# A change to a kernel

A Trainium2 kernel in raw Bass. Each change is traced through the code before it is run; then its result is given, and at the end why.

## The inputs

From the reference program:

~~~python
kernel_name = 'mk_recurrent_d2_jaxref_r4_5d000d'
~~~

The reference program's inputs, by name, type and shape:

~~~text
L0_attn_x: float32 [16, 1024, 256]
L0_attn_Wq: float32 [256, 256]
L0_attn_Wk: float32 [256, 256]
L0_attn_Wv: float32 [256, 256]
L0_attn_Wg: float32 [256, 256]
L0_attn_Wgk1: float32 [256, 16]
L0_attn_Wgk2: float32 [16, 256]
L0_attn_bgk2: float32 [256]
L0_attn_gamma: float32 [256]
L0_attn_beta: float32 [256]
L0_attn_Wout: float32 [256, 256]
L0_ffn_w_gate: float32 [256, 8]
L0_ffn_w_noise: float32 [256, 8]
L0_ffn_Wd: float32 [8, 256, 64]
L0_ffn_bd: float32 [8, 64]
L0_ffn_Wu: float32 [8, 64, 256]
L0_ffn_bu: float32 [8, 256]
L1_attn_Wq: float32 [256, 256]
L1_attn_bq: float32 [256]
L1_attn_Wk: float32 [256, 32]
L1_attn_bk: float32 [32]
L1_attn_Wv: float32 [256, 32]
L1_attn_bv: float32 [32]
L1_attn_Wo: float32 [256, 256]
L1_attn_bo: float32 [256]
L1_ffn_fast_b: float32 [16, 16]
L1_ffn_w_fc: float32 [1024, 256]
L1_ffn_w_proj: float32 [256, 1024]
L1_ffn_u: float32 [1024, 16]
L1_ffn_v: float32 [16, 256]
L1_ffn_gate: float32 []
~~~

## The kernel

This version passes the check below. Parts that the changes do not touch are left out, as marked.

~~~python
from contextlib import ExitStack
import numpy as np
import concourse.bass as bass
from concourse import mybir
F32 = mybir.dt.float32
F32R = mybir.dt.float32r
BF16 = mybir.dt.bfloat16
U32 = mybir.dt.uint32
ALU = mybir.AluOpType
ACT = mybir.ActivationFunctionType
AX = mybir.AxisListType
P = 128
D = 256
KD = D // P
S = 1024
NC = S // P
NG = S // 512
H = 16
DH = D // H
HH = H // 2
E = 8
BN = 64
EB = E * BN
RANK = 16
QB = 64
WIN = 64
HALF = WIN // 2
KW = 192
HID = 1024
MT = HID // P
# ... lines 31 to 33 left out
def build_program(nc, a, out, n_seq):
# ... lines 35 to 38 left out
    def sem(name):
        return ctx.enter_context(nc.semaphore(name))
    x_dram = a["L0_attn_x"].rearrange("b (c p) d -> (b c) p d", p=P)
    out_dram = out.rearrange("b (c p) d -> (b c) p d", p=P)
    ident = sb("ident", [P, P])
# ... lines 44 to 48 left out
    minus_half = sb("minus_half", [P, NC])
# ... lines 50 to 56 left out
    w_z = sb("w_z", [P, KD, D + E])
# ... lines 58 to 61 left out
    bc_gk = sb("bc_gk", [P, D])
# ... lines 63 to 66 left out
    xn = sb("xn", [P, NC, D])
    SH = S + 2 * HALF
    xt2 = sb("xt2", [P, KD, SH])
    xt = xt2[:, :, HALF:HALF + S]
    qt = sb("qt", [P, KD, S])
    k2 = sb("k2", [P, 2, SH])
# ... lines 73 to 78 left out
    logits = sb("logits", [P, NC, E])
# ... lines 80 to 91 left out
    vt = sb("vt", [P, HH, 4, DH])
# ... lines 93 to 105 left out
    ot = sb("ot", [P, 2, P])
# ... lines 107 to 120 left out
    w_kv2 = sb("w_kv2", [P, KD, 2, 2 * DH])
    w_k2r = sb("w_k2r", [P, KD, 2, HH, DH])
# ... lines 123 to 125 left out
    bc_v2 = sb("bc_v2", [P, 2 * DH])
    bc_o2 = sb("bc_o2", [P, D])
    fb_t = sb("fb_t", [RANK, RANK])
    ffn_gate = sb("ffn_gate", [P, 1])
    w_low = sb("w_low", [P, KD, P])
# ... lines 131 to 134 left out
    u_nat = sb("u_nat", [P, MT, RANK])
    u_hi = sb("u_hi", [P, MT, RANK], F32R)
    u_lo = sb("u_lo", [P, MT, RANK])
# ... lines 138 to 152 left out
    pr = xn[:, 0:4, :].rearrange("p c d -> p (c d)").rearrange("p (b h q) -> p b h q", b=2, q=QB)
# ... lines 154 to 164 left out
    z, zact, gk = am_flat.rearrange("p (c d) -> p c d", d=D), xn, attn2
    gk1_t, gk2, v_nat = (am_flat[0:RANK, i * D:(i + 1) * D] for i in range(3))
    cum_mid, first_half, second_half = (am_flat[:, 3 * D + i * P:3 * D + (i + 1) * P] for i in range(3))
# ... lines 168 to 174 stand in the diff
        (w_k[:], a["L0_attn_Wk"].rearrange("(k p) n -> p k n", p=P)),
        (w_q[:], a["L0_attn_Wq"].rearrange("(k p) n -> p k n", p=P)),
        (w_out[:], a["L0_attn_Wout"].rearrange("(k p) n -> p k n", p=P)),
        (w_z[:, :, D:D + E], a["L0_ffn_w_gate"].rearrange("(k p) n -> p k n", p=P)),
        (w_up[:], a["L0_ffn_Wu"].rearrange("(j e) b d -> (e b) j d", e=2)),
        (b_up[0:E, :], a["L0_ffn_bu"]),
        (bc_gk[:], a["L0_attn_bgk2"].partition_broadcast(P)),
# ... lines 182 to 184 left out
        (gk1_t[:], a["L0_attn_Wgk1"].rearrange("n r -> r n")),
        (gk2[:], a["L0_attn_Wgk2"]),
    ]
    loads += [
        (w_q2[:], a["L1_attn_Wq"].rearrange("(k p) n -> p k n", p=P)),
        (w_kv2[:, :, 0, :], a["L1_attn_Wk"].rearrange("(k p) n -> p k n", p=P)),
        (w_kv2[:, :, 1, :], a["L1_attn_Wv"].rearrange("(k p) n -> p k n", p=P)),
        (w_o2[:], a["L1_attn_Wo"].rearrange("(k p) n -> p k n", p=P)),
        (b_q2[:], a["L1_attn_bq"].rearrange("(k p) -> p k", p=P)),
        (bc_v2[:], a["L1_attn_bv"].partition_broadcast(P)),
        (bc_o2[:], a["L1_attn_bo"].partition_broadcast(P)),
# ... lines 196 to 204 stand in the diff
    for k in range(KD):
        loads.append((w_down[:, k, :].rearrange("p (e b) -> p e b", e=E),
                      a["L0_ffn_Wd"][:, k * P:(k + 1) * P, :].rearrange("e p b -> p e b")))
    with nc.Block() as block:
        @block.gpsimd
        def _(pool):
            done = [0]
            def link(ins):
                done[0] += 1
                ins.then_inc(cst, 1)
                pool.wait_ge(cst, done[0])
            def band(tile, width):
                link(nc.gpsimd.affine_select(out=tile, in_=tile, compare_op=ALU.is_ge, fill=BIG, base=0,
                                             pattern=[[1, width]], channel_multiplier=-1))
                link(nc.gpsimd.affine_select(out=tile, in_=tile, compare_op=ALU.is_ge, fill=BIG, base=WIN - 1,
                                             pattern=[[-1, width]], channel_multiplier=1))
            for t in (ident, second_half, same_q, band_or_one, chunk_band, gates, vt,
                      state, xt2, k2, w_low):
# ... lines 223 to 229 stand in the diff
            for base in (0, -QB):
                link(nc.gpsimd.affine_select(out=same_q[:], in_=same_q[:], compare_op=ALU.not_equal, fill=1.0,
                                             base=base, pattern=[[-1, QB]], channel_multiplier=1))
            link(nc.gpsimd.affine_select(out=causal[:], in_=causal[:], compare_op=ALU.is_ge, fill=0.0, base=0,
                                         pattern=[[1, P]], channel_multiplier=-1))
            link(nc.gpsimd.tensor_copy(cum_mid[:], causal[:]))
            link(nc.gpsimd.tensor_scalar(cum_mid[0:QB, :], cum_mid[0:QB, :], -1.0, None, ALU.add))
            link(nc.gpsimd.memset(first_half[QB:P, :], 0.0))
            link(nc.gpsimd.memset(second_half[QB:P, :], 1.0))
            for i, t in enumerate((cum_mid, first_half, second_half)):
                link(nc.gpsimd.tensor_copy(cumulator[:, i, :], t[:]))
            blocks = head_block[:].rearrange("p (h d) -> p h d", d=DH)
            for t, tail in ((blocks, [[0, DH]]), (head_mask[:], [])):
                link(nc.gpsimd.affine_select(out=t, in_=t, compare_op=ALU.is_ge, fill=0.0, base=0,
                                             pattern=[[-DH, HH]] + tail, channel_multiplier=1))
                link(nc.gpsimd.affine_select(out=t, in_=t, compare_op=ALU.is_ge, fill=0.0, base=DH - 1,
                                             pattern=[[DH, HH]] + tail, channel_multiplier=-1))
            for b in range(2):
                link(nc.gpsimd.memset(band_or_one[QB * b:QB * (b + 1), b, :], 1.0))
                rest = slice(QB * (1 - b), QB * (2 - b))
                band(band_or_one[rest, b, :], P)
            link(nc.gpsimd.tensor_scalar(minus_same[:], same_q[:], -1.0, None, ALU.mult))
            band(chunk_band[:], KW)
            for e in range(E):
                link(nc.gpsimd.memset(expert_no[:, e:e + 1], float(e)))
# ... lines 255 to 287 stand in the diff
                link(nc.vector.tensor_scalar(thr[:, 0, 0:n], scale[:], 0.5, None, ALU.mult))
                link(nc.vector.tensor_scalar(thr[:, 1, 0:n], scale[:], -0.5, None, ALU.mult))
                for m in range(n):
                    link(nc.vector.tensor_scalar(ter[:, m, :], nat[:, m, :], thr[:, 1, m:m + 1], None, ALU.is_lt))
                    link(nc.vector.scalar_tensor_tensor(ter[:, m, :], nat[:, m, :], thr[:, 0, m:m + 1],
                                                        ter[:, m, :], ALU.is_gt, ALU.subtract))
            link(nc.vector.reciprocal(rscale[:], scale_fc[:]))
            link(nc.vector.tensor_tensor(u_nat[:], u_nat[:], rscale[:].unsqueeze(2).broadcast_to([P, MT, RANK]),
# ... lines 296 to 317 stand in the diff
                if n >= 4:
                    pe.wait_ge(tern_act, n - 3)
                for j, part in enumerate(parts):
                    mm = nc.tensor.transpose(bank[2 + n % 4][:, j * P:(j + 1) * P], part, ident[:])
                mm.then_inc(tern_pe, 1)
                n += 1
            for k in range(KD):
                for m in range(0, MT, 4):
                    turn([fc_ter[:, m + j, k * P:(k + 1) * P] for j in range(4)])
            for m in range(0, MT, 2):
                turn([pj_ter[:, j % 2, (m + j // 2) * P:(m + j // 2 + 1) * P] for j in range(4)])
            for m in range(0, MT, 4):
                turn([u_st[:, m + j, :] for j in range(4)])
        @block.scalar
        def _(act):
            for b in range(2):
                rest = slice(QB * (1 - b), QB * (2 - b))
                for parity in range(2):
                    nc.scalar.copy(shift[rest, parity, b, :, :],
                                   same_q[rest, :].unsqueeze(1).broadcast_to([QB, H, QB]))
            targets = [fc_t[:, k, m * P:(m + 4) * P] for k in range(KD) for m in range(0, MT, 4)]
# ... lines 339 to 345 stand in the diff
            pool.wait_ge(tern_act, 10)
            nc.gpsimd.memset(gates[:], 0.0).then_inc(tern_clear, 1)
    names = ("xc_ok xtp_ok xt_ok zp_ok z_ok zabs_ok zexp_ok zln_ok gk_ok "
             "top_ok gsel gexp_ok gates_ok gtp_ok gt_ok qkp_ok qk_ok vg_ok kp_ok hp_ok hb_ok tg_ok sg_ok hg_ok ktok_ok "
             "qx_ok at_ok am_ok cum_ok din_ok dout_ok dst_ok vt_ok smid_ok end_ok ds_ok ssum_ok state_ok ot_ok "
             "ots_ok otok_ok o1_ok ost_ok ove_ok ors_ok onorm_ok ogam_ok obet_ok y_ok ytp_ok yt_ok s_ok hgtp_ok "
# ... lines 352 to 356 left out
    s = {n: sem(n) for n in names}
    turn_banks = (0, 3, 0, 3, 0, 3, 0, 7)
    qk_banks = (1, 2, 4, 1, 5, 6, 5, 6)
# ... lines 360 to 366 stand in the diff
              .then_inc(x_in[c], 16)
    def head_stats(dve, c):
        dve.wait_ge(x_in[c], 16)
# ... lines 370 to 374 left out
    def head_rstd(pool):
        pool.wait_ge(s["nst_ok"], 2 * NC)
        nc.gpsimd.tensor_scalar(veps[:], moments[:, :, 1], EPS, None, ALU.add).then_inc(s["nve_ok"], 1)
        pool.wait_ge(s["nve_ok"], 1)
        nc.gpsimd.tensor_tensor(rstd[:], veps[:], minus_half[:], ALU.pow).then_inc(s["nrs_ok"], 1)
    def head_normalise(dve, c):
        if c == 0:
# ... lines 382 to 413 stand in the diff
            head_load(sp, 0)
        @block.vector
        def _(dve):
            for c in range(NC):
                head_stats(dve, c)
            head_moments(dve)
# ... lines 420 to 443 stand in the diff
            @block.sync
            def _(sp):
                sp.wait_ge(out_done, seq * (16 * NC) + 1)
                for c in range(NC):
                    sp.dma_start(x[:, c, :], x_dram[bass.ds(seq * NC + c, 1), :, :].rearrange("o p d -> (o p) d"))\
                      .then_inc(s["xc_ok"], 16)
                sp.wait_ge(s["qx2_ok"], 2 * NC)
                head_load(sp, (seq + 1) % n_seq)
                for c in range(NC):
                    sp.wait_ge(s["y2_ok"], c + 1)
                    sp.dma_start(out_dram[bass.ds(seq * NC + c, 1), :, :].rearrange("o p d -> (o p) d"),
                                 x[:, c, :]).then_inc(out_done, 16)
            @block.gpsimd
            def _(pool):
                def head_queries(src, c, done):
                    for half in range(2):
                        nc.gpsimd.tensor_tensor(
                            qx[:, c % 2, half * HH:(half + 1) * HH, :],
                            src[:, half:half + 1, c * P:(c + 1) * P].broadcast_to([P, HH, P]),
                            head_mask[:].unsqueeze(2).broadcast_to([P, HH, P]), ALU.mult).then_inc(s[done], 1)
                def norm_affine(c):
                    pool.wait_ge(s["ost_ok"], 2 * c + 2)
                    nc.gpsimd.tensor_scalar(o_veps[:], o_mom[:, 1:2], EPS, None, ALU.add).then_inc(s["ove_ok"], 1)
# ... lines 467 to 469 left out
                    nc.gpsimd.tensor_tensor(o_rstd[:], o_veps[:], minus_half[:, 0:1], ALU.pow)\
                      .then_inc(s["ors_ok"], 1)
                    pool.wait_ge(s["onorm_ok"], c + 1)
                    nc.gpsimd.tensor_tensor(o_gam[:], o_norm[:], bc_gamma[:], ALU.mult).then_inc(s["ogam_ok"], 1)
# ... lines 474 to 476 left out
                    nc.gpsimd.tensor_tensor(o_bet[:], o_gam[:], bc_beta[:], ALU.add).then_inc(s["obet_ok"], 1)
# ... lines 478 to 482 left out
                def rstd2(part, lo, hi):
                    pool.wait_ge(s["st2"], 2 * hi)
                    nc.gpsimd.tensor_scalar(veps[:, lo:hi], moments[:, lo:hi, 1], EPS, None, ALU.add)\
                      .then_inc(s["ve2"], 1)
                    pool.wait_ge(s["ve2"], part + 1)
                    nc.gpsimd.tensor_tensor(rstd[:, lo:hi], veps[:, lo:hi], minus_half[:, lo:hi], ALU.pow)\
# ... lines 489 to 493 left out
                for c in range(NC):
# ... lines 495 to 498 left out
                    if c + 1 < NC:
# ... lines 500 to 502 left out
                        nc.gpsimd.tensor_tensor(
                            end_mask[:], decay_state[:, c % 2, 1, :].rearrange("p (h f) -> p h f", h=2),
                            head_block[:].unsqueeze(1).broadcast_to([P, 2, P]), ALU.mult).then_inc(s["end_ok"], 1)
# ... lines 506 to 535 left out
            def _(act):
# ... lines 537 to 584 left out
                for c in range(NC):
# ... lines 586 to 590 left out
                    if c + 1 < NC:
# ... lines 592 to 594 left out
                        nc.scalar.copy(ktok[:], bank[1][:, 0:D]).then_inc(s["ktok_ok"], 1)
# ... lines 596 to 600 left out
                    nc.scalar.copy(hgt[:], bank[2][:].rearrange("p (j t) -> p j t", t=P)).then_inc(s["hgt_ok"], 1)
# ... lines 602 to 604 left out
                    if c:
                        act.wait_ge(s["otok_ok"], c)
                    nc.scalar.copy(ot[:], bank[7][:, 0:D].rearrange("p (k t) -> p k t", k=KD))\
                      .then_inc(s["ots_ok"], 1)
# ... lines 609 to 612 left out
                def chunk_turned(c):
                    act.wait_ge(s["xt2p_ok"], c + 1)
                    nc.scalar.copy(xt[:, :, c * P:(c + 1) * P],
                                   bank[turn_banks[c]][:, 0:D].rearrange("p (k t) -> p k t", k=KD))\
                      .then_inc(s["xt2_ok"], 1)
                def queries_keys(n):
                    g, which, half = n // 4, n // 2 % 2, n % 2
                    act.wait_ge(s["qk2p_ok"], n + 1)
                    dst, bias = (kt, b_k2) if which else (q2, b_q2)
                    nc.scalar.activation(dst[:, half, g * 512:(g + 1) * 512], bank[qk_banks[n]][:],
# ... lines 623 to 628 left out
                def attention_turned(c):
# ... lines 630 to 632 left out
                    nc.scalar.copy(o2t, bank[0][:, 0:D])\
                      .then_inc(s["o2t_ok"], 1)
                def queries_bf(c, half):
# ... lines 636 to 638 left out
                    nc.scalar.copy(qx_bf[:, half * HH:(half + 1) * HH, :],
                                   qx[:, c % 2, half * HH:(half + 1) * HH, :]).then_inc(s["qxb_ok"], 1)
# ... lines 641 to 658 left out
                def squares(n):
# ... lines 660 to 662 left out
                    nc.scalar.copy(sq_hi[:, n % 3, :], sq[:, n % 3, :]).then_inc(s["sqh_ok"], 1)
# ... lines 664 to 670 left out
                def ffn_tanh(c):
                    act.wait_ge(s["ftp_ok"], c + 1)
                    if c:
                        act.wait_ge(s["f3_ok"], c)
# ... lines 675 to 680 stand in the diff
                            act.wait_ge(s["sq_ok"], n - 2)
                        nc.scalar.activation(relu[:, n % 3, :], bank[1 + n % 3][:], ACT.Relu,
# ... lines 683 to 690 stand in the diff
                        ffn_tanh(n - MT - 3)
                ffn_scaled(1)
                for c in range(4, NC):
                    ffn_tanh(c)
            @block.vector
            def _(dve):
                for c in range(NC):
                    nc.vector.max(top[:, c, :], logits[:, c, :]).then_inc(s["top_ok"], 1)
                dve.wait_ge(s["top_ok"], NC)
                nc.vector.tensor_sub(gdiff[:], top[:, :, 1], top[:, :, 0]).then_inc(s["top_ok"], 1)
                for c in range(NC):
                    nc.vector.max_index(top_i[:, c, :], top[:, c, :], logits[:, c, :]).then_inc(s["top_ok"], 1)
# ... lines 703 to 705 left out
                nc.vector.tensor_scalar(gden[:], gexp[:], 1.0, None, ALU.add).then_inc(s["gsel"], 1)
# ... lines 707 to 709 left out
                nc.vector.tensor_tensor(g_top[:, 1, :], gexp[:], g_top[:, 0, :], ALU.mult).then_inc(s["gsel"], 1)
                for r in range(2):
                    nc.vector.tensor_tensor(g_hit[:, r], top_f[:, :, r:r + 1].broadcast_to([P, NC, E]),
                                            expert_no[:].unsqueeze(1).broadcast_to([P, NC, E]), ALU.is_equal)\
                      .then_inc(s["gsel"], 1)
                dve.wait_ge(s["gsel"], 6)
                for r in range(2):
                    nc.vector.tensor_tensor(g_hit[:, r], g_hit[:, r],
                                            g_top[:, r, :].unsqueeze(2).broadcast_to([P, NC, E]), ALU.mult)\
                      .then_inc(s["gsel"], 1)
                dve.wait_ge(s["gsel"], 8)
                nc.vector.tensor_add(gates[:, :, 0:E], g_hit[:, 0], g_hit[:, 1]).then_inc(s["gates_ok"], 1)
# ... lines 722 to 730 left out
                def gated_output(c):
                    dve.wait_ge(s["obet_ok"], c + 1)
                    dve.wait_ge(s["sg_ok"], c + 1)
                    if c:
                        dve.wait_ge(s["ytp_ok"], c)
                    nc.vector.tensor_tensor(y_tok[:], o_bet[:], silu_g[:, c % 2, :], ALU.mult)\
                      .then_inc(s["y_ok"], 1)
                def normalise_output(c):
# ... lines 739 to 741 left out
                    nc.vector.tensor_scalar(o_norm[:], o_tok[:], o_mom[:, 0:1], o_rstd[:], ALU.subtract, ALU.mult)\
                      .then_inc(s["onorm_ok"], 1)
                def finish_chunk(c):
# ... lines 745 to 748 left out
                    nc.vector.scalar_tensor_tensor(sf[:], f_gate[:], 0.125, bank[6][:, 0:D], ALU.mult,
                                                   ALU.mult).then_inc(s["f2_ok"], 1)
# ... lines 751 to 756 left out
                def normalise2(c):
                    nc.vector.tensor_scalar(xn[:, c, :], x[:, c, :], moments[:, c, 0:1], rstd[:, c:c + 1],
                                            ALU.subtract, ALU.mult).then_inc(s["xn2_ok"], 1)
                def causal_scores(c, j):
# ... lines 761 to 763 left out
                    nc.vector.tensor_tensor(am[:, 4 * j:4 * j + 4, :],
                                            bank[5 + j % 2][:].rearrange("p (h t) -> p h t", t=P),
                                            causal[:].unsqueeze(1).broadcast_to([P, 4, P]), ALU.mult)\
                      .then_inc(s["am_ok"], 1)
                for c in range(NC):
# ... lines 769 to 772 left out
                    nc.vector.tensor_tensor(
                        vt[:, :, 0:4:3, :], bank[0][:, 0:D].rearrange("p (j e d) -> p j e d", e=2, d=DH),
                        decay_in[:, c % 2, :].rearrange("p (j e d) -> p j e d", e=2, d=DH), ALU.mult)\
                      .then_inc(s["vt_ok"], 1)
                    if c >= 2:
# ... lines 778 to 789 stand in the diff
                    if c:
                        dve.wait_ge(s["hgtp_ok"], c)
                    nc.vector.scalar_tensor_tensor(
                        hg[:].rearrange("p (e b) -> p e b", e=E), hb[:].rearrange("p (e b) -> p e b", e=E), 0.0,
                        gates[:, c, 0:E].unsqueeze(2).broadcast_to([P, E, BN]), ALU.max, ALU.mult)\
# ... lines 795 to 800 left out
                    nc.vector.tensor_tensor(state_mid[:], state[:],
                                            decay_state[:, c % 2, 0, :].rearrange("p (h f) -> p h f", h=2),
                                            ALU.mult).then_inc(s["smid_ok"], 1)
                    causal_scores(c, 3)
                    if c + 1 < NC:
                        dve.wait_ge(s["ds_ok"], c + 1)
                        dve.wait_ge(s["smid_ok"], c + 1)
                        nc.vector.tensor_tensor(state_sum[:], bank[0][:, 0:D].rearrange("p (h f) -> p h f", h=2),
                                                state_mid[:], ALU.add).then_inc(s["ssum_ok"], 1)
                        dve.wait_ge(s["ssum_ok"], c + 1)
                        dve.wait_ge(s["end_ok"], c + 1)
                        nc.vector.tensor_tensor(state[:], state_sum[:], end_mask[:], ALU.mult)\
# ... lines 813 to 819 left out
                    dve.wait_ge(s["otok_ok"], c + 1)
# ... lines 821 to 823 left out
                    nc.vector.tensor_tensor(o_tok[:], bank[7][:, D:2 * D], decay_out[:, c % 2, :], ALU.mult)\
# ... lines 825 to 830 left out
                    nc.vector.scalar_tensor_tensor(f_gate[:], tanh_f[:], 1.0, bank[5][:, 0:D], ALU.add, ALU.mult)\
# ... lines 832 to 838 left out
                gated_output(NC - 1)
# ... lines 840 to 878 left out
                def attention_out(c):
# ... lines 880 to 883 left out
                    nc.vector.reciprocal(rden[:], o_bank[:, :, DH]).then_inc(s["rden_ok"], 1)
# ... lines 885 to 887 left out
                    nc.vector.tensor_tensor(o2.rearrange("p (h d) -> p h d", d=DH), o_bank[:, :, 0:DH],
                                            rden[:].unsqueeze(2).broadcast_to([P, H, DH]), ALU.mult)\
                      .then_inc(s["o2_ok"], 1)
                def attention_bias(c):
                    dve.wait_ge(s["s2p_ok"], c + 1)
                    nc.vector.tensor_tensor(attn2[:, c, :], bank[0][:, D:2 * D], bc_o2[:], ALU.add)\
# ... lines 894 to 900 left out
                even = bank[0][:, 0:(NC + 1) * 2 * DH].rearrange("p (w g d) -> p w g d", g=2, d=DH)
                for g in range(2):
                    for dst, src, parity, first in ((slice(0, P), slice(0, P), 0, 0), (slice(0, QB), slice(QB, P), 1, 0),
                                                    (slice(QB, P), slice(0, QB), 1, 1)):
                        rows = dst.stop - dst.start
                        nc.vector.tensor_tensor(
                            v2[dst, parity:2 * NC:2, g, 0:DH], even[src, first:first + NC, g, :],
                            bc_v2[src, g * DH:(g + 1) * DH].unsqueeze(1).broadcast_to([rows, NC, DH]), ALU.add)\
                          .then_inc(s["v2_ok"], 1)
                dve.wait_ge(s["v2_ok"], 6)
                nc.vector.memset(v2[0:HALF, 0, :, 0:DH], 0.0).then_inc(s["v2_ok"], 1)
                nc.vector.memset(v2[P - HALF:P, 2 * NC - 1, :, 0:DH], 0.0).then_inc(s["v2_ok"], 1)
                keys_bf(1)
                for g in range(NG):
                    nc.vector.tensor_copy(xh[:, g], xt[:, :, g * 512:(g + 1) * 512]).then_inc(s["xh_ok"], 1)
# ... lines 916 to 930 left out
                def finish2(c):
                    dve.wait_ge(s["tf2_ok"], c + 1)
                    if c:
                        dve.wait_ge(s["f4_ok"], c)
                    nc.vector.scalar_tensor_tensor(f_gate[:], tanh_f[:], 1.0, bank[7 if c % 2 else 4][:, 0:D],
                                                   ALU.add, ALU.mult).then_inc(s["f3_ok"], 1)
                    dve.wait_ge(s["f3_ok"], c + 1)
                    if c:
                        dve.wait_ge(s["y2_ok"], c)
                    nc.vector.scalar_tensor_tensor(sf[:], f_gate[:], 0.5, attn2[:, c, :], ALU.mult, ALU.mult)\
                      .then_inc(s["f4_ok"], 1)
                    dve.wait_ge(s["f4_ok"], c + 1)
                    nc.vector.tensor_add(x[:, c, :], x[:, c, :], sf[:]).then_inc(s["y2_ok"], 1)
                for n in range(NG * MT + 1):
                    if MT + 2 <= n < MT + 6:
                        head_logits(dve, n - MT - 2)
                    if MT + 3 <= n < MT + 7:
                        finish2(n - MT - 3)
# ... lines 949 to 959 left out
                        head_stats(dve, 2 * n + 1)
                    if n == 4:
                        head_moments(dve)
# ... lines 963 to 971 stand in the diff
                    for k in range(KD):
                        mm = nc.tensor.matmul(dst, xt[:, k, c * P:(c + 1) * P], w[:, k, :], start=(k == 0),
                                              stop=(k == KD - 1))
                    return mm
                for n in range(8):
# ... lines 977 to 980 left out
                    for k in range(KD):
                        mm = nc.tensor.matmul(bank[4 + n % 4][:], w[:, k, half * P:(half + 1) * P],
                                              xt[:, k, g * 512:(g + 1) * 512], start=(k == 0), stop=(k == KD - 1))
# ... lines 984 to 996 left out
                for b in range(2):
                    for j in range(4):
                        mm = nc.tensor.transpose(bank[1 + b][:, j * P:(j + 1) * P], gates[:, 4 * b + j, :], ident[:])
                    mm.then_inc(s["gtp_ok"], 1)
                def output_turn(c):
                    pe.wait_ge(s["y_ok"], c + 1)
                    for k in range(KD):
# ... lines 1004 to 1009 stand in the diff
                        mm = nc.tensor.matmul(bank[6][:, 0:D], yt[:, k, :], w_out[:, k, :], start=(k == 0),
                                              stop=(k == KD - 1))
                    mm.then_inc(s["s_ok"], 1)
                for c in range(NC):
# ... lines 1014 to 1016 left out
                    if c + 1 < NC:
# ... lines 1018 to 1020 left out
                        for half in range(2):
                            mm = nc.tensor.transpose(bank[1][:, half * P:(half + 1) * P],
                                                     kt[:, half, c * P:(c + 1) * P], ident[:])
# ... lines 1024 to 1026 left out
                    for j in range(4):
# ... lines 1028 to 1032 left out
                        elif j == 0 and c:
                            pe.wait_ge(s["f1_ok"], c)
                        elif j == 1 and c >= 2:
# ... lines 1036 to 1043 left out
                    for j in range(EB // P):
                        mm = nc.tensor.transpose(bank[2][:, j * P:(j + 1) * P], hg[:, j * P:(j + 1) * P], ident[:])
# ... lines 1046 to 1053 left out
                    for half in range(2):
# ... lines 1055 to 1057 left out
                        for e in range(2):
                            for j in range(4):
                                mm = nc.tensor.matmul(bank[7][32 * j:32 * j + 32, half * P:(half + 1) * P],
                                                      vt[:, half * 4 + j, 2 * e:2 * e + 2, :],
                                                      am[:, half * HH + 2 * j + e, :], start=False, stop=(e == 1),
# ... lines 1063 to 1069 left out
                                                  ktok[:, half * P:(half + 1) * P],
                                                  vt[:, half * 4:half * 4 + 4, 0:4:3, :], start=True, stop=True)
                        mm.then_inc(s["ds_ok"], 1)
# ... lines 1073 to 1084 stand in the diff
                        pe.wait_ge(s["xt2_ok"], c - 1)
                    for k in range(KD):
                        mm = nc.tensor.transpose(bank[turn_banks[c]][:, k * P:(k + 1) * P],
                                                 xn[:, c, k * P:(k + 1) * P], ident[:])
                    mm.then_inc(s["xt2p_ok"], 1)
                def queries_keys(n):
# ... lines 1091 to 1094 left out
                    elif n == 4:
                        pe.wait_ge(s["tst_ok"], 2)
                    elif n == 5:
                        pe.wait_ge(s["f2_ok"], NC)
                    elif n >= 6:
                        pe.wait_ge(s["qk2_ok"], n - 1)
                    for k in range(KD):
                        w = w_k2r[:, k, half].rearrange("p r d -> p (r d)") if which \
                            else w_q2[:, k, half * P:(half + 1) * P]
                        mm = nc.tensor.matmul(bank[qk_banks[n]][:], w, xt[:, k, g * 512:(g + 1) * 512],
                                              start=(k == 0), stop=(k == KD - 1))
                    mm.then_inc(s["qk2p_ok"], 1)
                def window_values(lo, hi):
                    for j in range(lo, hi):
                        rows = P if j < NC else QB
                        for k in range(KD):
                            mm = nc.tensor.matmul(bank[0][0:rows, j * 2 * DH:(j + 1) * 2 * DH],
                                                  xt2[:, k, j * P:j * P + rows], w_kv2[:, k, 1, :],
                                                  start=(k == 0), stop=(k == KD - 1))
                    return mm
                def low_rank(g):
                    for k in range(KD):
                        mm = nc.tensor.matmul(bank[0 if g else 5][:], w_low[:, k, :],
                                              xt[:, k, g * 512:(g + 1) * 512], start=(k == 0), stop=(k == KD - 1))
                    mm.then_inc(s["tp_ok"], 1)
                def attention_turn(c):
# ... lines 1121 to 1123 left out
                    for k in range(KD):
                        mm = nc.tensor.transpose(bank[0][:, k * P:(k + 1) * P], o2[:, k * P:(k + 1) * P], ident[:])
# ... lines 1126 to 1141 left out
                def scores(n):
# ... lines 1143 to 1147 left out
                    nc.tensor.matmul(st, band_or_one[:, b, :], shift[:, c % 2, b, g * HH:(g + 1) * HH, :],
                                     start=True, stop=False)
                    nc.tensor.matmul(st, k2[:, g, c * P + b * QB:c * P + b * QB + P],
                                     qx[:, c % 2, g * HH:(g + 1) * HH, b * QB:(b + 1) * QB], start=False, stop=True)\
                      .then_inc(s["stp_ok"], 1)
                def values(n):
# ... lines 1154 to 1157 left out
                    for h in range(HH):
                        col = (g * HH + h) * DV
# ... lines 1160 to 1241 left out
                def ffn_turn(c):
                    if c % 4 == 0:
                        pe.wait_ge(s["ft_ok"], KD * (c // 4 + 1))
                    if c >= 2:
                        pe.wait_ge(s["f3_ok"], c - 1)
                    j = c % 4
                    for k in range(KD):
                        mm = nc.tensor.transpose(bank[7 if c % 2 else 4][:, k * P:(k + 1) * P],
                                                 ft[:, k, j * P:(j + 1) * P], ident[:])
# ... lines 1251 to 1256 stand in the diff
                    if n == 1:
                        attention_project(NC - 1)
# ... lines 1259 to 1266 stand in the diff
                        head_project(pe, n - MT - 2)
                    if MT + 3 <= n < MT + 7:
                        ffn_turn(n - MT - 3)
                project(NG * MT - 3)
                head_turn(pe, 6)
                project(NG * MT - 2)
# ... lines 1273 to 1281 stand in the diff
        def _(sp):
            sp.wait_ge(out_done, 16 * NC * n_seq + 1)
# ... lines 1284 to 1299 left out
~~~

## The check

Each version is built for the chip and then run in the instruction-level simulator with its race detector on. The run must end, and the outputs must be finite and agree with the reference within bounds. A version can fail by a data race, a semaphore race, a deadlock, NaN or inf, wrong values, a read of memory that it has not written, or a refusal by the build. The simulator fills memory that was never written with NaN and refuses most reads of bytes that still belong to an earlier tile. The race detector takes semaphore waits and drains, with what follows from them, as order. Queue order serves between TensorE's matmuls and transposes, except in the row-tile case below; on another engine it does not order a compute instruction's write after an earlier compute instruction's read, whatever the distance. It also counts as data races, when nothing orders them, two engines on one PSUM bank and 32-partition quadrant, reads included; two matmuls from different row tiles of one tiling mode into one bank and quadrant; and two Pool instructions in which different Q7 cores both read or both write the same 16 partitions, the cores being counted from each operand's start partition. A wait on an engine's compute instruction covers its earlier compute instructions. Most reads of SBUF or PSUM bytes last written under another tensor's name are refused, padding included.

## Change 1, to the kernel above

~~~diff
--- before.py
+++ after.py
@@ -168,7 +168,8 @@
     fc_nat, fc_ter, pj_nat, pj_ter = x, xn, qt, kt
     u_st = gates
     bank = [ctx.enter_context(nc.psum_tensor(f"bank{i}", [P, 512], F32)) for i in range(8)]
-    w_sem, cst, prep, prep_done = sem("w_sem"), sem("cst"), sem("prep"), sem("prep_done")
+    w_sem, nat_sem, cst, cleared = sem("w_sem"), sem("nat_sem"), sem("cst"), sem("cleared")
+    prep, prep_done, tern = sem("prep"), sem("prep_done"), sem("tern")
     loads = [
         (w_vg[:, :, 0:D], a["L0_attn_Wv"].rearrange("(k p) n -> p k n", p=P)),
         (w_vg[:, :, D:2 * D], a["L0_attn_Wg"].rearrange("(k p) n -> p k n", p=P)),
@@ -196,9 +197,11 @@
         (v_nat[:], a["L1_ffn_v"]),
         (fb_t[:], a["L1_ffn_fast_b"].rearrange("j i -> i j")),
         (ffn_gate[:], a["L1_ffn_gate"].partition_broadcast(P)),
-        (u_nat[:], a["L1_ffn_u"].rearrange("(m p) r -> p m r", p=P)),
+    ]
+    nat_loads = [
         (fc_nat[:], a["L1_ffn_w_fc"].rearrange("(m p) d -> p m d", p=P)),
         (pj_nat[:], a["L1_ffn_w_proj"].rearrange("(o p) h -> p o h", p=P)),
+        (u_nat[:], a["L1_ffn_u"].rearrange("(m p) r -> p m r", p=P)),
     ]
     for h in range(HH):
         loads.append((b_k2[h * DH:(h + 1) * DH, :], a["L1_attn_bk"].rearrange("(g d) -> d g", g=2)))
@@ -223,7 +226,7 @@
                 link(nc.gpsimd.memset(t[:], 0.0))
             for t in (causal, head_block, head_mask, first_half):
                 link(nc.gpsimd.memset(t[:], 1.0))
-            link(nc.gpsimd.memset(minus_half[:], -0.5))
+            nc.gpsimd.memset(minus_half[:], -0.5).then_inc(cleared, 1)
             link(nc.gpsimd.memset(v2[:], 1.0))
             link(nc.gpsimd.affine_select(out=ident[:], in_=ident[:], compare_op=ALU.not_equal, fill=1.0, base=0,
                                          pattern=[[-1, P]], channel_multiplier=1))
@@ -255,33 +258,12 @@
         @block.vector
         def _(dve):
             nc.vector.memset(b_up[:], 0.0).then_inc(prep, 1)
-            dve.wait_ge(prep_done, 1)
-            for k in range(KD):
-                nc.vector.tensor_copy(w_z[:, k, 0:D], bank[k][:, 0:D])
-        @block.tensor
-        def _(pe):
-            pe.wait_ge(w_sem, 16 * len(loads))
-            for k in range(KD):
-                mm = nc.tensor.matmul(bank[k][:, 0:D], gk1_t[:, k * P:(k + 1) * P], gk2[:], start=True, stop=True)
-            mm.then_inc(prep_done, 1)
-        @block.sync
-        def _(sp):
-            sp.wait_ge(prep, 1)
-            for dst, src in loads:
-                sp.dma_start(dst, src).then_inc(w_sem, 16)
-            sp.wait_ge(w_sem, 16 * len(loads))
-    tern, tern_pe, tern_act, tern_clear = sem("tern"), sem("tern_pe"), sem("tern_act"), sem("tern_clear")
-    with nc.Block() as block:
-        @block.vector
-        def _(dve):
             done = [0]
             def link(ins):
                 done[0] += 1
                 ins.then_inc(tern, 1)
                 dve.wait_ge(tern, done[0])
-            for k in range(KD):
-                link(nc.vector.tensor_copy(w_k2r[:, k], w_kv2[:, k, 0, :].rearrange("p (g d) -> p g d", g=2)
-                                           .unsqueeze(2).broadcast_to([P, 2, HH, DH])))
+            dve.wait_ge(nat_sem, 16 * len(nat_loads))
             for nat, ter, scale, n, width in ((fc_nat, fc_ter, scale_fc, MT, D), (pj_nat, pj_ter, scale_pj, KD, HID)):
                 link(nc.vector.tensor_reduce(scale[:], nat[:], AX.X, ALU.add, apply_absolute_value=True))
                 link(nc.vector.tensor_scalar(scale[:], scale[:], 1.0 / width, 1e-5, ALU.mult, ALU.max))
@@ -296,22 +278,42 @@
                                          ALU.mult))
             link(nc.vector.tensor_copy(u_hi[:], u_nat[:]))
             link(nc.vector.tensor_tensor(u_lo[:], u_nat[:], u_hi[:].bitcast(F32), ALU.subtract))
+            dve.wait_ge(cleared, 1)
             for r in (0, 2):
                 link(nc.vector.tensor_copy(u_st[:, :, 32 * r:32 * r + RANK], u_hi[:].bitcast(F32)))
                 link(nc.vector.tensor_copy(u_st[:, :, 32 * r + 32:32 * r + 32 + RANK], u_lo[:]))
-            dve.wait_ge(tern_pe, 1)
+            dve.wait_ge(prep_done, 2)
+            for k in range(KD):
+                nc.vector.tensor_copy(w_z[:, k, 0:D], bank[k][:, 0:D])
             for k in range(KD):
                 for r in range(4):
-                    link(nc.vector.tensor_scalar(w_low[:, k, 32 * r:32 * r + RANK], bank[k][:, 0:RANK],
-                                                 ffn_gate[:], None, ALU.mult))
-        n_ternary = 2 + 4 + 2 * MT + 4 + 2 * KD + 4 + 4
+                    nc.vector.tensor_scalar(w_low[:, k, 32 * r:32 * r + RANK], bank[2 + k][:, 0:RANK],
+                                            ffn_gate[:], None, ALU.mult)
+            for k in range(KD):
+                nc.vector.tensor_copy(w_k2r[:, k], w_kv2[:, k, 0, :].rearrange("p (g d) -> p g d", g=2)
+                                      .unsqueeze(2).broadcast_to([P, 2, HH, DH]))
         @block.tensor
         def _(pe):
+            pe.wait_ge(w_sem, 16 * len(loads))
             for k in range(KD):
-                mm = nc.tensor.matmul(bank[k][:, 0:RANK], v_nat[:, k * P:(k + 1) * P], fb_t[:], start=True,
+                mm = nc.tensor.matmul(bank[k][:, 0:D], gk1_t[:, k * P:(k + 1) * P], gk2[:], start=True, stop=True)
+            mm.then_inc(prep_done, 1)
+            for k in range(KD):
+                mm = nc.tensor.matmul(bank[2 + k][:, 0:RANK], v_nat[:, k * P:(k + 1) * P], fb_t[:], start=True,
                                       stop=True)
-            mm.then_inc(tern_pe, 1)
-            pe.wait_ge(tern, n_ternary)
+            mm.then_inc(prep_done, 1)
+        @block.sync
+        def _(sp):
+            for dst, src in nat_loads:
+                sp.dma_start(dst, src).then_inc(nat_sem, 16)
+            sp.wait_ge(prep, 1)
+            for dst, src in loads:
+                sp.dma_start(dst, src).then_inc(w_sem, 16)
+            sp.wait_ge(w_sem, 16 * len(loads))
+    tern_pe, tern_act, tern_clear = sem("tern_pe"), sem("tern_act"), sem("tern_clear")
+    with nc.Block() as block:
+        @block.tensor
+        def _(pe):
             n = 0
             def turn(parts):
                 nonlocal n
@@ -339,7 +341,7 @@
             targets += [pj_t[:, m:m + 2, :].rearrange("p m d -> p (m d)") for m in range(0, MT, 2)]
             targets += [u_t[:, m * P:(m + 4) * P] for m in range(0, MT, 4)]
             for n, target in enumerate(targets):
-                act.wait_ge(tern_pe, n + 2)
+                act.wait_ge(tern_pe, n + 1)
                 nc.scalar.copy(target, bank[2 + n % 4][:]).then_inc(tern_act, 1)
         @block.gpsimd
         def _(pool):
@@ -360,7 +362,8 @@
     x_in = [sem(f"x_in{c}") for c in range(NC)]
     out_done = sem("out_done")
     first, last = s[names[0]].num, x_in[-1].num
-    z_banks = (0, 0, 0, 0, 1, 2, 3, 1)
+    head_banks = {"before": ((4, 5, 6, 7, 4, 5, 6, 7), (0, 1, 2, 3, 0, 1, 2, 3)),
+                  "body": ((0, 0, 0, 0, 0, 0, 0, 0), (0, 0, 0, 0, 1, 2, 3, 1))}
     def head_load(sp, index):
         for c in range(NC):
             sp.dma_start(x_next[:, c, :], x_dram[bass.ds(index * NC + c, 1), :, :].rearrange("o p d -> (o p) d"))\
@@ -382,32 +385,41 @@
             dve.wait_ge(s["nrs_ok"], 1)
         nc.vector.tensor_scalar(xn[:, c, :], x_next[:, c, :], moments[:, c, 0:1], rstd[:, c:c + 1],
                                 ALU.subtract, ALU.mult).then_inc(s["nxn_ok"], 1)
-    def head_turn(pe, c):
+    def head_turn(pe, c, where="body"):
+        turned = bank[head_banks[where][0][c]]
         pe.wait_ge(s["nxn_ok"], c + 1)
-        if c > 4:
+        if where == "before":
+            if c >= 4:
+                pe.wait_ge(s["xt_ok"], c - 3)
+        elif c > 4:
             pe.wait_ge(s["xt_ok"], c)
         elif c:
             pe.wait_ge(s["z_ok"], 2 * c)
         for k in range(KD):
-            mm = nc.tensor.transpose(bank[0][:, k * P:(k + 1) * P], xn[:, c, k * P:(k + 1) * P], ident[:])
+            mm = nc.tensor.transpose(turned[:, k * P:(k + 1) * P], xn[:, c, k * P:(k + 1) * P], ident[:])
         mm.then_inc(s["xtp_ok"], 1)
-    def head_turned(act, c):
+    def head_turned(act, c, where="body"):
+        turned = bank[head_banks[where][0][c]]
         act.wait_ge(s["xtp_ok"], c + 1)
-        nc.scalar.copy(xt[:, :, c * P:(c + 1) * P], bank[0][:, 0:D].rearrange("p (k t) -> p k t", k=KD))\
+        nc.scalar.copy(xt[:, :, c * P:(c + 1) * P], turned[:, 0:D].rearrange("p (k t) -> p k t", k=KD))\
           .then_inc(s["xt_ok"], 1)
-    def head_project(pe, c):
+    def head_project(pe, c, where="body"):
+        out = bank[head_banks[where][1][c]]
         pe.wait_ge(s["xt_ok"], c + 1)
-        if c == 7:
+        if where == "before" and c >= 4:
+            pe.wait_ge(s["z_ok"], 2 * (c - 3))
+        elif c == 7:
             pe.wait_ge(s["z_ok"], 10)
         for cols in (slice(0, D), slice(D, D + E)):
             for k in range(KD):
-                mm = nc.tensor.matmul(bank[z_banks[c]][:, cols], xt[:, k, c * P:(c + 1) * P], w_z[:, k, cols],
+                mm = nc.tensor.matmul(out[:, cols], xt[:, k, c * P:(c + 1) * P], w_z[:, k, cols],
                                       start=(k == 0), stop=(k == KD - 1))
         mm.then_inc(s["zp_ok"], 1)
-    def head_logits(dve, c):
+    def head_logits(dve, c, where="body"):
+        out = bank[head_banks[where][1][c]]
         dve.wait_ge(s["zp_ok"], c + 1)
-        nc.vector.tensor_tensor(z[:, c, :], bank[z_banks[c]][:, 0:D], bc_gk[:], ALU.add).then_inc(s["z_ok"], 1)
-        nc.vector.tensor_copy(logits[:, c, :], bank[z_banks[c]][:, D:D + E]).then_inc(s["z_ok"], 1)
+        nc.vector.tensor_tensor(z[:, c, :], out[:, 0:D], bc_gk[:], ALU.add).then_inc(s["z_ok"], 1)
+        nc.vector.tensor_copy(logits[:, c, :], out[:, D:D + E]).then_inc(s["z_ok"], 1)
     with nc.Block() as block:
         @block.sync
         def _(sp):
@@ -420,24 +432,22 @@
             for c in range(NC):
                 head_normalise(dve, c)
             for c in range(NC):
-                head_logits(dve, c)
+                head_logits(dve, c, "before")
         @block.gpsimd
         def _(pool):
             head_rstd(pool)
             nc.gpsimd.memset(attn2[:, 0, 0:1], 0.0).then_inc(out_done, 1)
         @block.tensor
         def _(pe):
-            for c in range(4):
-                head_turn(pe, c)
-                head_project(pe, c)
-            for c in range(4, NC):
-                head_turn(pe, c)
-            for c in range(4, NC):
-                head_project(pe, c)
+            for c in range(NC + 1):
+                if c < NC:
+                    head_turn(pe, c, "before")
+                if c:
+                    head_project(pe, c - 1, "before")
         @block.scalar
         def _(act):
             for c in range(NC):
-                head_turned(act, c)
+                head_turned(act, c, "before")
     nc.all_engine_barrier(sems_to_clear=range(first, last + 1))
     with nc.Fori(0, n_seq) as seq:
         with nc.Block() as block:
@@ -675,6 +685,8 @@
                     nc.scalar.activation(tanh_f[:], bank[7 if c % 2 else 4][:, 0:D], ACT.Tanh, scale=0.5)\
                       .then_inc(s["tf2_ok"], 1)
                 for n in range(NG * MT + 2):
+                    if MT + 2 <= n < MT + 2 + NC:
+                        head_turned(act, n - MT - 2)
                     if n < NG * MT:
                         act.wait_ge(s["h2p_ok"], n + 1)
                         if n >= 3:
@@ -683,8 +695,6 @@
                                              scale=scale_fc[:, n % MT:n % MT + 1]).then_inc(s["relu_ok"], 1)
                     if 1 <= n <= NG * MT:
                         squares(n - 1)
-                    if MT + 2 <= n < MT + 2 + NC:
-                        head_turned(act, n - MT - 2)
                     if n == MT + 2:
                         ffn_scaled(0)
                     if MT + 3 <= n < MT + 7:
@@ -778,12 +788,12 @@
                         dve.wait_ge(s["y_ok"], c - 1)
                     nc.vector.scalar_tensor_tensor(silu_g[:, c % 2, :], tanh_g[:], 1.0, bank[0][:, D:2 * D],
                                                    ALU.add, ALU.mult).then_inc(s["sg_ok"], 1)
-                    if c:
-                        gated_output(c - 1)
                     dve.wait_ge(s["hp_ok"], c + 1)
                     if c:
                         dve.wait_ge(s["hg_ok"], c)
                     nc.vector.tensor_add(hb[:], bank[2][:], bc_down[:]).then_inc(s["hb_ok"], 1)
+                    if c:
+                        gated_output(c - 1)
                     causal_scores(c, 0)
                     causal_scores(c, 1)
                     dve.wait_ge(s["hb_ok"], c + 1)
@@ -963,9 +973,14 @@
                     if 7 <= n < 11:
                         head_normalise(dve, 2 * (n - 7))
                         head_normalise(dve, 2 * (n - 7) + 1)
-                for c in range(4, NC):
-                    head_logits(dve, c)
-                    finish2(c)
+                head_logits(dve, 4)
+                finish2(4)
+                finish2(5)
+                head_logits(dve, 5)
+                finish2(6)
+                finish2(7)
+                head_logits(dve, 6)
+                head_logits(dve, 7)
             @block.tensor
             def _(pe):
                 def token_major(dst, c, w):
@@ -1004,6 +1019,11 @@
                         mm = nc.tensor.transpose(bank[7][:, k * P:(k + 1) * P], y_tok[:, k * P:(k + 1) * P],
                                                  ident[:])
                     mm.then_inc(s["ytp_ok"], 1)
+                def attention_token_major(c):
+                    pe.wait_ge(s["ots_ok"], c + 1)
+                    for k in range(KD):
+                        mm = nc.tensor.transpose(bank[7][:, D + k * P:D + (k + 1) * P], ot[:, k, :], ident[:])
+                    mm.then_inc(s["otok_ok"], 1)
                 def output_project(c):
                     pe.wait_ge(s["yt_ok"], c + 1)
                     for k in range(KD):
@@ -1073,12 +1093,12 @@
                     pe.wait_ge(s["hgt_ok"], c + 1)
                     for j in range(EB // P):
                         nc.tensor.matmul(bank[5][:, 0:D], hgt[:, j, :], w_up[:, j, :], start=(j == 0), stop=False)
+                        if j == 1 and c == NC - 1:
+                            attention_token_major(c)
                     nc.tensor.matmul(bank[5][:, 0:D], gates_t[:, c, :], b_up[:], start=False, stop=True)\
                       .then_inc(s["f_ok"], 1)
-                    pe.wait_ge(s["ots_ok"], c + 1)
-                    for k in range(KD):
-                        mm = nc.tensor.transpose(bank[7][:, D + k * P:D + (k + 1) * P], ot[:, k, :], ident[:])
-                    mm.then_inc(s["otok_ok"], 1)
+                    if c < NC - 1:
+                        attention_token_major(c)
                 def chunk_turn(c):
                     pe.wait_ge(s["xn2_ok"], c + 1)
                     if c >= 2:
@@ -1251,6 +1271,8 @@
                     mm.then_inc(s["ftp_ok"], 1)
                 for n in range(NG * MT):
                     hidden(n, 0)
+                    if n >= MT + 2:
+                        head_turn(pe, n - MT - 2)
                     hidden(n, 1)
                     if n == 0:
                         attention_turn(NC - 1)
@@ -1259,8 +1281,6 @@
                     if n == 2:
                         pe.wait_ge(s["s2_ok"], NC)
                         low_rank(1)
-                    if n >= MT + 2:
-                        head_turn(pe, n - MT - 2)
                     if n >= 3:
                         project(n - 3)
                     if MT + 2 <= n < MT + 6:
@@ -1273,9 +1293,14 @@
                 head_turn(pe, 7)
                 project(NG * MT - 1)
                 pe.wait_ge(s["relu_ok"], NG * MT)
-                for c in range(4, NC):
-                    head_project(pe, c)
-                    ffn_turn(c)
+                head_project(pe, 4)
+                ffn_turn(4)
+                ffn_turn(5)
+                head_project(pe, 5)
+                ffn_turn(6)
+                ffn_turn(7)
+                head_project(pe, 6)
+                head_project(pe, 7)
         nc.all_engine_barrier(sems_to_clear=range(first, last + 1))
     with nc.Block() as block:
         @block.sync
~~~

### Trace

1. The hunks, in order.
 - Semaphores `nat_sem`, `cleared` added; `tern` moved earlier.
 - `nat_loads` split off: `fc_nat`, `pj_nat`, `u_nat`.
 - The `minus_half` memset increments `cleared` instead of `cst`.
 - Ternary work on DVE moves into the first block with Pool's constants. The `w_z`, `w_low`, `w_k2r` writes follow it. The low-rank matmuls use banks 2 and 3.
 - ACT's `tern_pe` wait becomes `n + 1`.
 - The head helpers take banks from `head_banks`; "before" turns in 4-7 and projects in 0-3.
 - The before-block PE order is interleaved.
 - ACT's `head_turned` goes ahead of relu; PE's `head_turn` goes between `hidden(n, 0)` and `hidden(n, 1)`.
 - DVE's `hb` add goes ahead of `gated_output(c - 1)`.
 - The last `attention_token_major` goes inside the up-projection.
 - The tails on DVE and PE are reordered.

2. Loads. SP issues three nat loads, 48 on `nat_sem`, and DVE waits `16 * len(nat_loads)` = 48. That is the full total, so all have landed. `loads` still waits for `prep`, which orders the `b_up` memset before its DMA. PE waits the full `w_sem`, and `prep_done` 2 carries that to DVE's reads of `ffn_gate` and `w_kv2`. These orders hold.

3. `cleared`. Pool's linked memsets cover ident through `w_low`, then four tiles of ones, then `minus_half` with `cleared` 1. `link` counts only its own increments, so dropping one leaves `cst` consistent. A wait on `cleared` covers the earlier Pool memsets. DVE has `dve.wait_ge(cleared, 1)` just before the `u_st` copies; `u_st = gates`, which Pool clears. The later `w_low` writes are covered too. Those two closures are good, but they concern only writes after that wait.

4. Which DVE writes come before the `cleared` wait? They are `b_up`, `ter` in `fc_ter` = `xn` and `pj_ter` = `kt`, the scales, `thr`, `rscale`, `u_nat`, `u_hi`, `u_lo`. Does Pool write any of these bytes in this block? Its clearing list is `ident, second_half, same_q, band_or_one, chunk_band, gates, vt, state, xt2, k2, w_low`. The tiles `xn`, `x` and `qt` are not in it. `k2` is.

5. Is `kt` inside `k2`? Its definition is in lines left out (73 to 78). The printed uses say a lot. `k2` is `[P, 2, SH]`, SH = 1024 + 64, beside `xt2`, whose middle is `xt = xt2[:, :, HALF:HALF + S]`. The layer-1 projection writes `dst[:, half, g * 512:(g + 1) * 512]` with `dst` = `kt`, bias `b_k2`. The score matmul reads `k2[:, g, c * P + b * QB:...]`, a window shifted by HALF with zero padding. No printed instruction other than the memset writes `k2` by name. For the scores to see keys, `kt` should be the middle of `k2`, as `xt` is of `xt2`. The definition itself remains unseen, so this is a strong inference.

6. Trace that pair. Pool: `link(nc.gpsimd.memset(t[:], 0.0))` with t = `k2` writes columns 0 to 1087 of both halves. DVE: after nat_sem 48 and the fc pass, `ter[:, m, :]` for the pj pair, m = 0 and 1, writes 1024 columns of `kt`, first by `is_lt`, then by `is_gt`/`subtract`. DVE's waits until then are `nat_sem` and its own `tern`. `nat_sem` is incremented by DMAs that wait for nothing, and `tern` only by DVE. Neither follows from Pool. In the other direction Pool waits only on `cst`, its own. So the two writes have no order. Previously the ternary pass stood in a later block. The long fc pass makes it likely that the memset lands first, but elapsed time is not order to the detector.

7. The second preparation block. `tern_pe` now starts at turn 0, and ACT waits `n + 1`: 1 for turn 0, 10 for the last. Targets are 4 + 4 + 2 = 10, which matches Pool's `tern_act` 10. Turn 4 reuses bank 2 after `tern_act` 1. Banks 2 and 3 were read by DVE in the earlier block. This closes.

8. Before-block. Turn 4 uses bank 4 and waits `xt_ok` 1; turn 7 waits `xt_ok` 4. Project 4 uses bank 0 and waits `z_ok` 2, from `head_logits(0)`; project 7 waits 8. DVE reaches logits 0 after all eight normalisations, which need nothing from PE. There is no cycle, and the turned and projected banks are disjoint.

9. FFN loop, MT = 8. At n = 10 PE issues hidden 0, turn 0, hidden 1, project 7, head project 0. ACT's `head_turned(0)` waits only for turn 0, then takes relu. At n = 11 turn 1 waits `z_ok` 2, whose chain is head project 0 at n = 10 and logits 0. At n = 15 turn 5 waits `xt_ok` 5, copied by ACT at n = 14. After the loop, turns 6 and 7 precede project 15, which needs ACT's n = 16 work. The transposes go to bank 0 while the hidden group is in banks 1 to 3, so no zero region is shared.

10. Tail. PE: project 4 (bank 1), turns 4, 5, project 5 (bank 2), turns 6, 7, projects 6 (bank 3), 7 (bank 1). `ffn_turn(6)` waits `f3_ok` 5 from `finish2(4)`, and `ffn_turn(7)` waits 6 from `finish2(5)`; both stand before logits 5 on DVE. Project 7 waits `z_ok` 10, logits 4. No cycle appears.

11. Chunk loop. The `hb` add now waits `hp_ok` c+1 before `y_ok` c is given. It would deadlock if PE's `output_turn(c - 1)` stood before the bank 2 projection; those PE lines are left out. At c = 7 the transposes wait `ots_ok` 8. ACT copies `hgt` before `ot`, with three lines between them left out. The bank 7 transposes leave the open bank 5 group alone.

12. Weighing. The sequences in 7 to 10 hold and step 11 is undecided by printed lines. Step 6 is met in the first block, on every schedule as an unordered pair, given the inferred view of step 5. The forecast is a data race between Pool's clearing of `k2` and DVE's ternary writes through `pj_ter = kt`, with the `cleared` wait coming too late to order them.

Verdict before the run: it fails with a data race (chance of passing: 27 in 100).

### Result

The version failed with a data race.

~~~text
RaceCondition: Single-core race (core 0)
WRITE(k2) without proper synchronization with prior op WRITE(k2) which is Pool instruction #14, but this WRITE is only synchronized with Pool instructions through #4.
Prior Instruction I-70 :  PL Memset wait:S[cst]>=9 out=[dt.float32@k2_set:[[2176, 128], [1, 2176]]] mode=Const constant=0  update:S[cst]++1
Current Instruction I-219 : DVE TensorScalarPtr wait:S[tern]>=24 out=[dt.float32@k2_set+32:[[2176, 128], [1, 1024]]] in=[dt.float32@qt_set:[[2048, 128], [1, 1024]], dt.float32@thr_set+8:[[16, 128], [1, 1]]] op0=AluOpType.is_lt reverse0=False op1=AluOpType.bypass reverse1=False apply_transpose=False is_tensor_scalar_addr=False is_scalar_tensor_tensor=False is_tensor_tensor_scan=False negate_second_output=False  update:S[tern]++1
~~~

## Trying a fix

Step 6 found it. I-70, Pool #14, is the zero `memset` of `k2`; I-219 is the first `is_lt` into `pj_ter`, columns 32 to 1055 of `k2`. DVE holds Pool only through #4. The projection pass needs `cleared` 1 before its first write; the fc pass does not.

~~~diff
--- before.py
+++ after.py
@@ -270,4 +270,6 @@
                 link(nc.vector.tensor_scalar(thr[:, 0, 0:n], scale[:], 0.5, None, ALU.mult))
                 link(nc.vector.tensor_scalar(thr[:, 1, 0:n], scale[:], -0.5, None, ALU.mult))
+                if ter is pj_ter:
+                    dve.wait_ge(cleared, 1)
                 for m in range(n):
                     link(nc.vector.tensor_scalar(ter[:, m, :], nat[:, m, :], thr[:, 1, m:m + 1], None, ALU.is_lt))
~~~

`cleared` follows the `k2` memset on Pool, so both projection rows of writes come after it. Pool's linked instructions wait only on `cst`, so no cycle arises, and the later wait for the same count 1 stays harmless. The fc pass still overlaps the clearing. The remaining risk is a fault hidden so far, chiefly the `hb` add moved ahead of `gated_output(c - 1)`, whose PE partner is left out. Chance of passing: 77 in 100.

The patched version passed the check.

The run confirms that one wait on `cleared` ahead of the projection writes closes the race, and that the old order hid no second fault that the check reports. The patched version was not run on a chip. The patch cures the fault: it gives up only the overlap of Pool's clearing with the projection writes and what follows them, and keeps the fc pass free. The later wait on `cleared` is now redundant.

## Why change 1 failed

A write to bytes that another engine writes needs synchronization with that prior write; the message states this rule. In the passing kernel the ternary pass stood in a later `nc.Block()` than Pool's constants, and that boundary gave the order.

The Trainium skill's architecture overview calls unsynchronised access by parallel engines a real hazard: a memset that lands after the ternary writes would zero ternary weights (not run).

The trace in hindsight. The forecast was right. Step 6 decided it, and step 3 had shown that `cleared` serves only writes after its wait. Step 5 rested on left-out lines and inferred that `kt` is the middle of `k2`; the message settles this with an offset of 32, which is HALF, and a row of 2176 = 2 * 1088. Step 11 left open the order of `output_turn(c - 1)` and the bank 2 projection; the patched version leaves those lines alone and passed, so no deadlock arises there in the simulator. The same pass supports steps 7 to 10.

To carry over. When work is moved into an earlier block beside another engine's memsets, resolve each output alias to its underlying tensor and check that the first write to bytes that a memset clears is ordered after that memset, by a wait, a block boundary or what follows from them. A wait that stands only before the writes to a tile cleared under another name is too late for the earlier ones.
